# A change to a kernel

A Trainium2 kernel in raw Bass. Each change is traced through the code before it is run; then its result is given, and at the end why.

## The inputs

From the reference program:

~~~python
kernel_name = 'mk_recurrent_d1_jaxref_r4_5c8bf4'
~~~

The reference program's inputs, by name, type and shape:

~~~text
L0_attn_x: float32 [8, 512, 256]
L0_attn_W1q: float32 [256, 256]
L0_attn_b1q: float32 [256]
L0_attn_W2q: float32 [256, 256]
L0_attn_b2q: float32 [256]
L0_attn_W1k: float32 [256, 256]
L0_attn_b1k: float32 [256]
L0_attn_W2k: float32 [256, 256]
L0_attn_b2k: float32 [256]
L0_attn_W1v: float32 [256, 256]
L0_attn_b1v: float32 [256]
L0_attn_W2v: float32 [256, 256]
L0_attn_b2v: float32 [256]
L0_attn_ln_w: float32 [256]
L0_attn_ln_b: float32 [256]
L0_ffn_W1: float32 [1024, 256]
L0_ffn_b1: float32 [1024]
L0_ffn_W2: float32 [256, 1024]
L0_ffn_b2: float32 [256]
~~~

## The kernel

This version passes the check below. Parts that the changes do not touch are left out, as marked.

~~~python
import concourse.bass as bass
from concourse import mybir
from contextlib import ExitStack
FP32 = mybir.dt.float32
FP32R = mybir.dt.float32r
ALU = mybir.AluOpType
ACT = mybir.ActivationFunctionType
P = 128
B, T, C = 8, 512, 256
F = 4 * C
TT = T // P
CK = C // P
FT = F // P
# ... lines 14 to 20 stand in the diff
AT_X0 = 2
S_COLS = [T - j * P for j in range(TT)]
S_AT = [sum(S_COLS[:j]) for j in range(TT)]
COL_B1, COL_B2, COL_F1 = 0, 6, 10
ROW_B2V, ROW_F2, ROW_LNW, ROW_LNB = range(4)
WARM_UP = 9
def gated_block(nc, x, x_t, x_norm_rows, w_qkv, w1t, w2t, cols, rows, out):
    ctx = ExitStack()
    with ctx:
        def sb(name, shape, dt=FP32):
            return ctx.enter_context(nc.sbuf_tensor(name, shape, dt))
        def sem(name):
            return ctx.enter_context(nc.semaphore(name))
# ... lines 34 to 38 left out
        col = sb("col", [P, 18])
        row = sb("row", [P, 4, C])
        w = {"hi": sb("w_hi", [P, 5, CK, C], FP32R), "lo": sb("w_lo", [P, 5, CK, C], FP32R)}
        z_bias = sb("z_bias", [P, CK])
        d_weight = sb("d_weight", [P, CK])
        d_const = sb("d_const", [P, 1])
        w1q = sb("w1q", [P, CK, F], FP32R)
        w2q = sb("w2q", [P, FT, C], FP32R)
        abs_sum = sb("abs_sum", [P, 2])
# ... lines 48 to 52 left out
        gw = sb("gw", [P, TT, C])
        v32 = sb("v32", [P, TT, C])
        v = {"hi": sb("v_hi", [P, TT, C], FP32R), "lo": sb("v_lo", [P, TT, C], FP32R)}
# ... lines 56 to 61 left out
        eps, v_shift, o_ms = small[:, 0:1], small[:, 8:8 + CK + 1], small[:, 16:16 + TT]
        o_var = sb("o_var", [P, TT])
        o_rstd = sb("o_rstd", [P, TT])
        xT32 = y[:].rearrange("p t c -> p (t c)").rearrange("p (k t) -> p k t", k=CK)
        x_norm_all = xn[:].rearrange("p t c -> p (t c)")
        x_mean_all, x_rstd_all = (x_norm_all.rearrange("q (p n t) -> q n t p", n=2, t=TT)[:, n] for n in range(2))
        xT = {"hi": sb("xT_hi", [P, CK, T], FP32R), "lo": sb("xT_lo", [P, CK, T], FP32R)}
        raw_qkv = sb("raw_qkv", [P, 6, CK, C])
        g = {"hi": sb("g_hi", [P, 6, T], FP32R), "lo": sb("g_lo", [P, 6, T], FP32R)}
        r = {"hi": sb("r_hi", [P, FT, T], FP32R), "lo": sb("r_lo", [P, FT, T], FP32R)}
        z = {"hi": sb("z_hi", [P, CK, T], FP32R), "lo": sb("z_lo", [P, CK, T], FP32R)}
        e32 = sb("e32", [P, T])
        e = {"hi": sb("e_hi", [P, T], FP32R), "lo": sb("e_lo", [P, T], FP32R)}
        d = sb("d", [P, TT])
        s32 = sb("s32", [P, sum(S_COLS)])
        s = {"hi": sb("s_hi", [P, sum(S_COLS)], FP32R), "lo": sb("s_lo", [P, sum(S_COLS)], FP32R)}
# ... lines 78 to 91 stand in the diff
        qkv_loaded = [sem(f"qkv_loaded{n}") for n in range(6)]
        raw1_loaded, raw2_loaded = sem("raw1_loaded"), sem("raw2_loaded")
        ident_zero, consts_made, causal_filled = sem("ident_zero"), sem("consts_made"), sem("causal_filled")
# ... lines 95 to 101 stand in the diff
        x_stats_made, x_var_made, x_rstd_made, xn_made = (
            sem("x_stats_made"), sem("x_var_made"), sem("x_rstd_made"), sem("xn_made"))
        x0_stats_made, x0_var_made, x0_rstd_made = (
            [sem(f"{n}{h}") for h in range(2)] for n in ("x0_stats_made", "x0_var_made", "x0_rstd_made"))
        b2q_beside, wq_hi_made, wq_split, bias_read = (
            sem("b2q_beside"), sem("wq_hi_made"), sem("wq_split"), sem("bias_read"))
        less_made, more_made, w2_rest_quantized = sem("less_made"), sem("more_made"), sem("w2_rest_quantized")
        xT_summed, l1_summed, f1_summed, z_summed, d_summed, v_summed, y_summed, s_summed, o_summed = (
            sem(n) for n in ("xT_summed", "l1_summed", "f1_summed", "z_summed", "d_summed", "v_summed", "y_summed",
                             "s_summed", "o_summed"))
        l1_whole, f1_whole = sem("l1_whole"), sem("f1_whole")
        d_read, v_read, y_read, s_read, o_read = (
            sem(n) for n in ("d_read", "v_read", "y_read", "s_read", "o_read"))
        xT_loaded, x_norm_stored, x_norm_loaded = sem("xT_loaded"), sem("x_norm_stored"), sem("x_norm_loaded")
        xT_centred, xT_normalised = sem("xT_centred"), sem("xT_normalised")
        xT_hi_made, xT_split = sem("xT_hi_made"), sem("xT_split")
        g_split, r_split = sem("g_split"), sem("r_split")
        e_half, e_made, e_hi_made, e_split = sem("e_half"), sem("e_made"), sem("e_hi_made"), sem("e_split")
        z_hi_made, z_split = sem("z_hi_made"), sem("z_split")
        v_hi_made, v_split = sem("v_hi_made"), sem("v_split")
        s_hi_made, s_split = sem("s_hi_made"), sem("s_split")
        silu_made, s_made, s_gated = sem("silu_made"), sem("s_made"), sem("s_gated")
        v_shift_made, v_centred = sem("v_shift_made"), sem("v_centred")
# ... lines 125 to 132 stand in the diff
            for first, fills, read, per_batch, before in STAGES:
                if first <= at < first + fills:
                    return read, per_batch, before + at - first + 1
        block = ctx.enter_context(nc.Block())
        @block.sync
        def _(sp):
            def load_x(b):
                sp.dma_start(x_all[:, b], x[b].rearrange("(t p) c -> p t c", p=P)).then_inc(x_loaded, 16)
            def load_square(n):
                sp.dma_start(raw_qkv[:, n], w_qkv[n].rearrange("(k p) c -> p k c", p=P)).then_inc(qkv_loaded[n], 16)
            sp.dma_start(x_all[:, 0, 0:2], x[0, 0:2 * P].rearrange("(t p) c -> p t c", p=P)).then_inc(x0_loaded[0], 16)
            sp.dma_start(w2q_raw[:, :, 0:C], w_qkv[3].rearrange("(k p) c -> p k c", p=P)).then_inc(qkv_loaded[3], 16)
# ... lines 145 to 150 left out
            sp.dma_start(raw1, w1t.rearrange("(k p) f -> p k f", p=P)).then_inc(raw1_loaded, 16)
            sp.dma_start(raw2, w2t.rearrange("(f p) c -> p f c", p=P)).then_inc(raw2_loaded, 16)
            def load_xT(b):
                sp.dma_start(xT32, x_t[b].rearrange("(k p) t -> p k t", p=P)).then_inc(xT_loaded, 16)
            def spread_x_norm(b):
                sp.wait_ge(x_rstd_made, b)
                sp.dma_start(x_norm_rows[b], x_norm[:]).then_inc(x_norm_stored, 16)
                sp.wait_ge(x_norm_stored, 16 * b)
# ... lines 159 to 165 stand in the diff
                load_x(b)
            sp.wait_ge(w1_quantized, 2)
            sp.wait_ge(w2_quantized, 1)
            sp.wait_ge(w2_rest_quantized, 1)
            with sp.Fori(RAW1, B) as b:
                sp.wait_ge(x_loaded, 16 * b - 16)
                load_x(b)
            def store(b, t, tiles, ready):
                sp.wait_ge(out_made, ready)
# ... lines 175 to 187 left out
        def _(pool):
# ... lines 189 to 199 left out
            def x_rstd_of(b):
                pool.wait_ge(x_var_made, b)
                nc.gpsimd.tensor_tensor(x_rstd, x_var[:], neg_half[:], ALU.pow).then_inc(x_rstd_made, 1)
            pool.wait_ge(consts_made, 5)
            for h in range(2):
                half = slice(2 * h, 2 * h + 2)
                pool.wait_ge(x0_var_made[h], 1)
                nc.gpsimd.tensor_tensor(x_rstd[:, half], x_var[:, half], neg_half[:, half],
                                        ALU.pow).then_inc(x0_rstd_made[h], 1)
            pool.wait_ge(xn_made, TT)
            pool.wait_ge(qkv_loaded[0], 16)
            nc.gpsimd.tensor_copy(w["hi"][:, 0], raw_qkv[:, 0]).then_inc(wq_hi_made, 1)
# ... lines 212 to 217 stand in the diff
                                        ALU.add).then_inc(v_centred, 1)
            nc.gpsimd.tensor_scalar(row[:, ROW_B2V], row[:, ROW_B2V], v_shift[:, CK:CK + 1], None,
                                    ALU.add).then_inc(v_centred, 1)
            pool.wait_ge(v_centred, CK + 1)
            nc.gpsimd.tensor_copy(w["hi"][:, 4], raw_qkv[:, 5]).then_inc(w2v_hi_made, 1)
            pool.wait_ge(w2v_hi_made, 1)
# ... lines 224 to 230 stand in the diff
                pool.wait_ge(less_made, 1)
# ... lines 232 to 256 stand in the diff
                    nc.gpsimd.tensor_tensor(o_rstd[:, half], o_var[:, half], neg_half[:, half],
                                            ALU.pow).then_inc(o_rstd_made, 1)
                def offset(h):
                    half = slice(2 * h, 2 * h + 2)
                    pool.wait_ge(o_read, 4 * i + 2 * h + 2)
# ... lines 262 to 269 stand in the diff
            with pool.Fori(1, B - 1) as i:
                batch(i)
            batch(B - 1, last=True)
        @block.scalar
        def _(act):
            act.dma_start(x_all[:, 0, 2:4], x[0, 2 * P:T].rearrange("(t p) c -> p t c", p=P)).then_inc(x0_loaded[1], 16)
            act.dma_start(col[:], cols).then_inc(cols_loaded, 16)
            act.wait_ge(consts_made, 5)
            nc.scalar.activation(v_shift[:, 0:1], eps, ACT.Gelu).then_inc(gelu_loaded, 1)
            nc.scalar.copy(ones_r[:], ones[:]).then_inc(ones_rounded, 1)
            act.wait_ge(cols_loaded, 16)
            nc.scalar.copy(w2q_raw[:, :, C], col[:, COL_B2:COL_B2 + CK]).then_inc(b2q_beside, 1)
            def weight_hi(n, raw):
                act.wait_ge(qkv_loaded[raw], 16)
                nc.scalar.copy(w["hi"][:, n], raw_qkv[:, raw]).then_inc(w_hi_made, 1)
            def abs_sum1():
# ... lines 286 to 296 stand in the diff
                act.wait_ge(gelu_loaded, 1)
                for k, src in enumerate([raw_qkv[:, 5, 0], raw_qkv[:, 5, 1], row[:, ROW_B2V]]):
                    nc.scalar.activation(o_square[:, k], src, ACT.Identity, scale=-1.0 / C,
                                         accum_out=v_shift[:, k:k + 1]).then_inc(v_shift_made, 1)
            def xT_hi(b):
                act.wait_ge(f1_summed, 8 * b)
                for k in range(CK):
                    act.wait_ge(xT_normalised, CK * (b - 1) + k + 1)
                    nc.scalar.copy(xT["hi"][:, k], xT32[:, k]).then_inc(xT_hi_made, 1)
            weight_hi(1, 1)
            act.dma_start(row[:], rows.rearrange("(o r) c -> o r c", o=1).broadcast_to((P, 4, C))).then_inc(rows_loaded, 16)
# ... lines 308 to 316 stand in the diff
                    act.wait_ge(l1_summed, 6 * i + p + 1)
                    b1 = col[:, COL_B1 + m:COL_B1 + m + 1]
# ... lines 319 to 327 stand in the diff
                for k in range(CK):
# ... lines 329 to 350 stand in the diff
                    act.wait_ge(v_shift_made, CK + 1)
# ... lines 352 to 370 stand in the diff
                    silu(2, 1, 3 * i + 2)
                    silu(3, 1, 3 * i + 3)
            batch(0, first=True)
            with act.Fori(1, B - 1) as i:
                batch(i)
            batch(B - 1, last=True)
            act.wait_ge(out_made, 2 * B + 1)
            act.dma_start(out[B - 1, 3 * P:T], x_all[:, B - 1, 3]).then_inc(stored, 16)
        @block.vector
        def _(dve):
            STEPS = TT + 5
            def aggregate(stats, part, mean, var, steps, ready, made, tiles=slice(0, TT)):
                even_mean, even_sq, odd_mean, odd_sq = (stats[:, tiles, n] for n in (1, 2, 4, 5))
                part, mean, var = part[:, :, tiles], mean[:, tiles], var[:, tiles]
                dve.wait_ge(steps, ready)
                nc.vector.tensor_tensor(part[:, 0], even_mean, odd_mean, ALU.add).then_inc(steps, 1)
                nc.vector.tensor_tensor(part[:, 1], even_mean, odd_mean, ALU.subtract).then_inc(steps, 1)
# ... lines 388 to 393 left out
            def x_statistics(b, second=False):
                dve.wait_ge(x_loaded, 16 * b)
                if not second:
                    dve.wait_ge(x_norm_stored, 16 * b - 16)
                for t in range(TT):
                    nc.vector.bn_stats(x_stats[:, t], x_all[:, b, t]).then_inc(x_stats_made, 1)
                aggregate(x_stats, x_part, x_mean, x_var, x_stats_made, STEPS * (b - 1) + TT, x_var_made)
# ... lines 401 to 407 left out
            def x_normalise0():
                for h in range(2):
                    dve.wait_ge(x0_rstd_made[h], 1)
                    for t in (2 * h, 2 * h + 1):
                        nc.vector.tensor_scalar(xn[:, t], x_all[:, 0, t], x_mean[:, t:t + 1], x_rstd[:, t:t + 1],
                                                ALU.subtract, ALU.mult).then_inc(xn_made, 1)
            def xT_lo(b, src):
                for k in range(CK):
                    dve.wait_ge(xT_hi_made, 2 * b + k + 1)
                    nc.vector.tensor_tensor(xT["lo"][:, k], src[k], xT["hi"][:, k].bitcast(FP32),
                                            ALU.subtract).then_inc(xT_split, 1)
            def thresholds(n):
                dve.wait_ge(gamma_summed, n + 1)
                nc.vector.tensor_scalar(thr[:, n:n + 1], GAMMA[n], 0.5 / (C * F), 0.5 * EPS,
                                        ALU.mult, ALU.add).then_inc(thr_made, 1)
                nc.vector.tensor_scalar(neg_thr[:, n:n + 1], GAMMA[n], -0.5 / (C * F), -0.5 * EPS,
                                        ALU.mult, ALU.add).then_inc(thr_made, 1)
            def quantise(raw, quant, n, scratch, done, flagged):
                nc.vector.tensor_scalar(scratch, raw, neg_thr[:, n:n + 1], None, ALU.is_lt).then_inc(flags_made, 1)
                dve.wait_ge(flags_made, flagged)
                nc.vector.scalar_tensor_tensor(quant, raw, thr[:, n:n + 1], scratch,
# ... lines 429 to 497 stand in the diff
                        dve.wait_ge(v_centred, CK + 1)
                    nc.vector.tensor_tensor(v32[:, 2 * n:2 * n + 2],
                                            bank[(AT_V + n) % BANKS][:].rearrange("p (t c) -> p t c", t=2),
                                            row[:, ROW_B2V:ROW_B2V + 1].broadcast_to((P, 2, C)),
                                            ALU.add).then_inc(v_read, 1)
                dve.wait_ge(d_summed, i + 1)
                for t in range(TT):
# ... lines 505 to 515 stand in the diff
                    src = bank[(AT_S + j) % BANKS]
                    last_op = nc.vector.scalar_tensor_tensor(s32[:, S_AT[j]:S_AT[j] + P], src[:, 0:P], d[:, j:j + 1],
                                                             causal[:], ALU.add, ALU.mult)
                    if S_COLS[j] > P:
                        last_op = nc.vector.tensor_scalar(s32[:, S_AT[j] + P:S_AT[j] + S_COLS[j]], src[:, P:S_COLS[j]],
                                                          d[:, j:j + 1], INV_SCALE, ALU.add, ALU.mult)
                    last_op.then_inc(s_read, 1)
                def s_lo(j):
                    dve.wait_ge(s_hi_made, 4 * i + j + 1)
# ... lines 525 to 548 stand in the diff
                                            bank[at % BANKS][:, 0:tiles * C].rearrange("p (t c) -> p t c", t=tiles),
                                            row[:, ROW_F2:ROW_F2 + 1].broadcast_to((P, tiles, C)),
                                            ALU.add).then_inc(y_read, 1)
                def finish(t, tiles, n):
                    part = slice(t, t + tiles)
                    dve.wait_ge(s_made, 2 * i + (1 if t == 0 else 2))
                    dve.wait_ge(silu_made, 2 * i + n)
                    nc.vector.tensor_tensor(gw[:, part], gw[:, part], y[:, part], ALU.mult).then_inc(s_gated, 1)
                    dve.wait_ge(s_gated, 2 * i + n)
# ... lines 558 to 573 stand in the diff
                batch(i)
            batch(B - 1, last=True)
        @block.tensor
        def _(pe):
            def claim(i, at, first=False):
                read, per_batch, count = reading_of((at - BANKS) % FILLS)
                if at >= BANKS:
                    pe.wait_ge(read, per_batch * i + count)
                elif not first:
                    pe.wait_ge(read, per_batch * (i - 1) + count)
                return bank[at % BANKS]
            def transpose_x0(tiles):
                for t in tiles:
                    pe.wait_ge(xn_made, t + 1)
                    for k in range(CK):
                        last = nc.tensor.transpose(bank[AT_X0 + k][:, t * P:(t + 1) * P],
                                                   xn[:, t, k * P:(k + 1) * P], ident[:])
                        if t == TT - 1:
                            last.then_inc(xT_summed, 1)
# ... lines 593 to 595 left out
            def split_product(dst, pairs, before_low=None):
                for n, (a, b) in enumerate(pairs):
                    if before_low and n == len(pairs) - CK:
                        pe.wait_ge(*before_low)
                    last = nc.tensor.matmul(dst, a, b, start=(n == 0), stop=(n == len(pairs) - 1))
                return last
# ... lines 602 to 615 stand in the diff
            def ffn_out(i, at, tiles):
                dst = claim(i, at)
                for n, t in enumerate(tiles):
                    last = split_product(dst[:, n * C:(n + 1) * C],
# ... lines 620 to 628 stand in the diff
                        pe.wait_ge(bias_read, 1)
                    dst = claim(i, AT_L1 + p, first)
                    h = slice((m % 2) * P, (m % 2 + 1) * P)
# ... lines 632 to 652 stand in the diff
                    for t in (2 * n, 2 * n + 1):
                        done = split_product(dst[:, (t % 2) * C:(t % 2 + 1) * C],
                                             [(g[a][:, 4 + k, t * P:(t + 1) * P], w[b][:, 4, k])
                                              for a, b in FULL for k in range(CK)])
                    done.then_inc(v_summed, 1)
                if first:
# ... lines 659 to 701 stand in the diff
    from concourse.bass_utils import run_bass_kernel_spmd
    def by_partition(name):
        return np.asarray(inputs[name]).reshape(-1, P).T
# ... lines 705 to 725 left out
~~~

## The check

Each version is built for the chip and then run in the instruction-level simulator with its race detector on. The run must end, and the outputs must be finite and agree with the reference within bounds. A version can fail by a data race, a semaphore race, a deadlock, NaN or inf, wrong values, a read of memory that it has not written, or a refusal by the build. The simulator fills memory that was never written with NaN and refuses most reads of bytes that still belong to an earlier tile.

## Change 1, to the kernel above

~~~diff
--- before.py
+++ after.py
@@ -14,7 +14,7 @@
 EPS = 1e-5
 INV_SCALE = 1.0 / float((C * T) ** 0.5)
 FULL = (("hi", "hi"), ("lo", "hi"), ("hi", "lo"))
-AT_L1, AT_K, AT_V, AT_D, AT_S, AT_F1, AT_O, AT_Y0, AT_Y1 = 0, 6, 8, 10, 11, 15, 23, 27, 28
+AT_L1, AT_K, AT_V, AT_D, AT_F1, AT_S, AT_Y0, AT_Y1, AT_O, AT_Y2 = 0, 6, 8, 10, 11, 19, 23, 24, 25, 29
 FILLS, BANKS = 32, 8
 AT_NONE = (30, 31)
 ORDER = (2, 3, 0, 1, 4, 5)
@@ -78,14 +78,15 @@
         w2q_raw = sb("w2q_raw", [P, CK, C + 1])
         o_square = sb("o_square", [P, TT, C])
         bank = [ctx.enter_context(nc.psum_tensor(f"bank{n}", [P, T], FP32)) for n in range(BANKS)]
-        GAMMA = (bank[7][:, 0:1], bank[4][:, 0:1])
+        GAMMA = (bank[3][:, 0:1], bank[3][:, 1:2])
         FOLD = (bank[6], bank[7])
         FOLD_Z, FOLD_D = bank[5][:, 0:CK], bank[5][:, CK:CK + 1]
         RAW1, RAW2 = B - 4, B - 2
         raw1 = x_all[:, RAW1:RAW1 + 2].rearrange("p a t c -> p (a t c)").rearrange("p (k f) -> p k f", k=CK)
         raw2 = x_all[:, RAW2:RAW2 + 2].rearrange("p a t c -> p (a t c)").rearrange("p (f c) -> p f c", f=FT)
-        flags = s32[:, 0:F]
-        less = v32[:].rearrange("p t c -> p (t c)").rearrange("p (f c) -> p f c", c=C)
+        flags = s32[:]
+        FQ = 5
+        less = gw[:, 0:FT - FQ]
         abs_out = r["lo"][:, 0:4].rearrange("p a t -> p (a t)")
         x0_loaded = [sem(f"x0_loaded{h}") for h in range(2)]
         x_loaded, cols_loaded, rows_loaded = sem("x_loaded"), sem("cols_loaded"), sem("rows_loaded")
@@ -95,7 +96,7 @@
         ones_rounded = sem("ones_rounded")
         w_hi_made, w_split, w2v_hi_made, w2v_split = (
             sem("w_hi_made"), sem("w_split"), sem("w2v_hi_made"), sem("w2v_split"))
-        folded, fold_hi_made, fold_read = sem("folded"), sem("fold_hi_made"), sem("fold_read")
+        folded, biases_folded, fold_hi_made, fold_read = sem("folded"), sem("biases_folded"), sem("fold_hi_made"), sem("fold_read")
         abs1_summed, abs2_summed, gamma_summed, thr_made = sem("abs1_summed"), sem("abs2_summed"), sem("gamma_summed"), sem("thr_made")
         gelu_loaded = sem("gelu_loaded")
         flags_made, w1_quantized, w2_quantized = sem("flags_made"), sem("w1_quantized"), sem("w2_quantized")
@@ -125,8 +126,9 @@
         o_ms_made, o_var_made, o_rstd_made = sem("o_ms_made"), sem("o_var_made"), sem("o_rstd_made")
         out_made, stored = sem("out_made"), sem("stored")
         STAGES = ((AT_L1, 6, g_split, 6, 0), (AT_K, 2, z_split, 2, 0), (AT_V, 2, v_read, 2, 0),
-                  (AT_D, 1, d_read, TT, TT - 1), (AT_S, TT, s_read, TT, 0), (AT_F1, FT, r_split, FT, 0),
-                  (AT_O, TT, o_read, TT, 0), (AT_Y0, 1, y_read, 3, 0), (AT_Y1, 2, y_read, 3, 1))
+                  (AT_D, 1, d_read, TT, TT - 1), (AT_F1, FT, r_split, FT, 0), (AT_S, TT, s_read, TT, 0),
+                  (AT_Y0, 1, y_read, 3, 0), (AT_Y1, 1, y_read, 3, 1), (AT_O, TT, o_read, TT, 0),
+                  (AT_Y2, 1, y_read, 3, 2))
         def reading_of(at):
             if at in AT_NONE:
                 at -= BANKS
@@ -159,7 +161,6 @@
                 sp.dma_start(x_norm_all, x_norm_rows[b].rearrange("(o p) n t -> o (p n t)", o=1).broadcast_to((P, 2 * T))
                              ).then_inc(x_norm_loaded, 16)
             load_xT(1)
-            sp.wait_ge(xT_summed, CK)
             spread_x_norm(1)
             for b in range(2, RAW1):
                 sp.wait_ge(x_loaded, 16 * b - 16)
@@ -212,6 +213,7 @@
             pool.wait_ge(wq_hi_made, 1)
             nc.gpsimd.tensor_tensor(w["lo"][:, 0], raw_qkv[:, 0], w["hi"][:, 0].bitcast(FP32),
                                     ALU.subtract).then_inc(wq_split, 1)
+            x_rstd_of(1)
             pool.wait_ge(v_shift_made, CK + 1)
             for k in range(CK):
                 nc.gpsimd.tensor_scalar(raw_qkv[:, 5, k], raw_qkv[:, 5, k], v_shift[:, k:k + 1], None,
@@ -224,7 +226,7 @@
             nc.gpsimd.tensor_tensor(w["lo"][:, 4], raw_qkv[:, 5], w["hi"][:, 4].bitcast(FP32),
                                     ALU.subtract).then_inc(w2v_split, 1)
             def quantise_rest():
-                rest = slice(FT // 2, FT)
+                rest = slice(FQ, FT)
                 pool.wait_ge(thr_made, 4)
                 nc.gpsimd.tensor_scalar(less, raw2[:, rest], neg_thr[:, 1:2], None, ALU.is_lt).then_inc(less_made, 1)
                 nc.gpsimd.tensor_scalar(w2q[:, rest], raw2[:, rest], thr[:, 1:2], None, ALU.is_gt).then_inc(more_made, 1)
@@ -232,25 +234,27 @@
                 pool.wait_ge(more_made, 1)
                 nc.gpsimd.tensor_tensor(w2q[:, rest], w2q[:, rest].bitcast(FP32), less,
                                         ALU.subtract).then_inc(w2_rest_quantized, 1)
-            def xT_normalise(b):
+            def xT_normalise(b, after=None):
                 pool.wait_ge(xT_loaded, 16 * b)
                 pool.wait_ge(x_norm_loaded, 16 * b)
                 for k in range(CK):
+                    if after and k:
+                        pool.wait_ge(after, 1)
                     half = xT32[:, k].rearrange("q (t p) -> q t p", t=TT)
                     nc.gpsimd.tensor_tensor(half, half, x_mean_all, ALU.subtract).then_inc(xT_centred, 1)
                     pool.wait_ge(xT_centred, CK * (b - 1) + k + 1)
                     nc.gpsimd.tensor_tensor(half, half, x_rstd_all, ALU.mult).then_inc(xT_normalised, 1)
             def batch(i, first=False, last=False):
                 if not last:
-                    x_rstd_of(i + 1)
-                    xT_normalise(i + 1)
+                    if not first:
+                        x_rstd_of(i + 1)
+                    xT_normalise(i + 1, w1_quantized if first else None)
+                if first:
+                    pool.wait_ge(w1_quantized, 2)
+                    quantise_rest()
                 pool.wait_ge(v_hi_made, i + 1)
                 nc.gpsimd.tensor_tensor(v["lo"][:], v32[:], v["hi"][:].bitcast(FP32),
                                         ALU.subtract).then_inc(v_split, 1)
-                if first:
-                    pool.wait_ge(s_split, TT - 1)
-                    pool.wait_ge(v_split, 1)
-                    quantise_rest()
                 def o_rstd_of(h):
                     half = slice(2 * h, 2 * h + 2)
                     pool.wait_ge(o_var_made, 2 * i + h + 1)
@@ -262,8 +266,8 @@
                     nc.gpsimd.tensor_tensor(gw[:, half], gw[:, half], row[:, ROW_LNB:ROW_LNB + 1].broadcast_to((P, 2, C)),
                                             ALU.add).then_inc(s_made, 1)
                 o_rstd_of(0)
+                offset(0)
                 o_rstd_of(1)
-                offset(0)
                 offset(1)
             pool.wait_ge(rows_loaded, 16)
             batch(0, first=True)
@@ -286,11 +290,6 @@
                 act.wait_ge(raw1_loaded, 16)
                 nc.scalar.activation(abs_out, raw1.rearrange("p a b -> p (a b)"), ACT.Abs,
                                      accum_out=abs_sum[:, 0:1]).then_inc(abs1_summed, 1)
-            def abs_sum2():
-                act.wait_ge(raw2_loaded, 16)
-                act.wait_ge(abs1_summed, 1)
-                nc.scalar.activation(abs_out, raw2.rearrange("p a b -> p (a b)"), ACT.Abs,
-                                     accum_out=abs_sum[:, 1:2]).then_inc(abs2_summed, 1)
             def v_shifts():
                 act.wait_ge(qkv_loaded[5], 16)
                 act.wait_ge(rows_loaded, 16)
@@ -308,9 +307,10 @@
             for k in range(CK):
                 act.wait_ge(xT_summed, k + 1)
                 nc.scalar.copy(xT["hi"][:, k], bank[AT_X0 + k][:]).then_inc(xT_hi_made, 1)
-            act.wait_ge(folded, 1)
-            for n in range(CK):
+            def fold_hi(n):
+                act.wait_ge(folded, n + 1)
                 nc.scalar.copy(w["hi"][:, 3, n], FOLD[n][:, 0:C]).then_inc(fold_hi_made, 1)
+            fold_hi(0)
             weight_hi(2, 2)
             def batch(i, first=False, last=False):
                 for p, m in enumerate(ORDER):
@@ -319,9 +319,10 @@
                     pre = bank[(AT_L1 + p) % BANKS]
                     nc.scalar.activation(g["hi"][:, m], pre[:], ACT.Gelu, bias=b1)
                     nc.scalar.activation(pre[:], pre[:], ACT.Gelu, bias=b1).then_inc(l1_whole, 1)
-                    if first and p == 0:
+                    if first and p == 1:
+                        fold_hi(1)
                         v_shifts()
-                    if first and p == 1:
+                    if first and p == 2:
                         abs_sum1()
                 if first:
                     act.wait_ge(bias_read, 1)
@@ -329,22 +330,25 @@
                     act.wait_ge(z_summed, 2 * i + k + 1)
                     nc.scalar.activation(z["hi"][:, k], bank[(AT_K + k) % BANKS][:], ACT.Identity,
                                          bias=z_bias[:, k:k + 1]).then_inc(z_hi_made, 1)
-                if first:
-                    abs_sum2()
-                act.wait_ge(v_read, 2 * i + 2)
-                nc.scalar.copy(v["hi"][:], v32[:]).then_inc(v_hi_made, 1)
+                def v_hi():
+                    act.wait_ge(v_read, 2 * i + 2)
+                    nc.scalar.copy(v["hi"][:], v32[:]).then_inc(v_hi_made, 1)
+                if not first:
+                    v_hi()
+                for f in range(FT):
+                    act.wait_ge(f1_summed, 8 * i + f + 1)
+                    if first and f == 0:
+                        act.wait_ge(abs1_summed, 1)
+                    b1 = col[:, COL_F1 + f:COL_F1 + f + 1]
+                    pre = bank[(AT_F1 + f) % BANKS]
+                    nc.scalar.activation(r["hi"][:, f], pre[:], ACT.Relu, bias=b1)
+                    nc.scalar.activation(pre[:], pre[:], ACT.Relu, bias=b1).then_inc(f1_whole, 1)
+                    if first and f == 3:
+                        v_hi()
                 for j in range(TT):
                     act.wait_ge(s_read, 4 * i + j + 1)
                     at = slice(S_AT[j], S_AT[j] + S_COLS[j])
                     nc.scalar.copy(s["hi"][:, at], s32[:, at]).then_inc(s_hi_made, 1)
-                for f in range(FT):
-                    act.wait_ge(f1_summed, 8 * i + f + 1)
-                    if first and f == 0:
-                        act.wait_ge(abs2_summed, 1)
-                    b1 = col[:, COL_F1 + f:COL_F1 + f + 1]
-                    pre = bank[(AT_F1 + f) % BANKS]
-                    nc.scalar.activation(r["hi"][:, f], pre[:], ACT.Relu, bias=b1)
-                    nc.scalar.activation(pre[:], pre[:], ACT.Relu, bias=b1).then_inc(f1_whole, 1)
                 if not last:
                     xT_hi(i + 1)
                 if first:
@@ -352,19 +356,20 @@
                 else:
                     act.wait_ge(o_ms_made, 4 * i)
                     act.wait_ge(o_rstd_made, 2 * i)
-                for t in range(TT):
-                    act.wait_ge(o_summed, 4 * i + t + 1)
-                    nc.scalar.activation(o_square[:, t], bank[(AT_O + t) % BANKS][:, 0:C], ACT.Square, scale=C ** -0.5,
-                                         accum_out=o_ms[:, t:t + 1]).then_inc(o_ms_made, 1)
-                    if t % 2:
-                        half = slice(t - 1, t + 1)
-                        act.wait_ge(o_ms_made, 4 * i + t + 1)
-                        nc.scalar.activation(o_var[:, half], o_ms[:, half], ACT.Identity,
-                                             bias=eps).then_inc(o_var_made, 1)
+                def squares(h):
+                    half = slice(2 * h, 2 * h + 2)
+                    for t in (2 * h, 2 * h + 1):
+                        act.wait_ge(o_summed, 4 * i + t + 1)
+                        nc.scalar.activation(o_square[:, t], bank[(AT_O + t) % BANKS][:, 0:C], ACT.Square, scale=C ** -0.5,
+                                             accum_out=o_ms[:, t:t + 1]).then_inc(o_ms_made, 1)
+                    act.wait_ge(o_ms_made, 4 * i + 2 * h + 2)
+                    nc.scalar.activation(o_var[:, half], o_ms[:, half], ACT.Identity, bias=eps).then_inc(o_var_made, 1)
                 def silu(t, tiles, ready):
                     act.wait_ge(y_read, ready)
                     nc.scalar.activation(y[:, t:t + tiles], y[:, t:t + tiles], ACT.Silu).then_inc(silu_made, 1)
+                squares(0)
                 silu(0, 2, 3 * i + 1)
+                squares(1)
                 if not last:
                     silu(2, 2, 3 * i + 3)
                 else:
@@ -429,69 +434,81 @@
                                                ALU.is_gt, ALU.subtract).then_inc(done, 1)
             def quantise1(h):
                 part = slice(h * (F // 2), (h + 1) * (F // 2))
-                quantise(raw1[:, :, part], w1q[:, :, part], 0, flags.rearrange("p (k f) -> p k f", k=CK),
+                quantise(raw1[:, :, part], w1q[:, :, part], 0, flags[:, 0:F].rearrange("p (k f) -> p k f", k=CK),
                          w1_quantized, h + 1)
             def quantise2():
                 dve.wait_ge(thr_made, 4)
                 dve.wait_ge(w1_quantized, 2)
-                quantise(raw2[:, 0:FT // 2], w2q[:, 0:FT // 2], 1, flags.rearrange("p (f c) -> p f c", c=C),
+                quantise(raw2[:, 0:FQ], w2q[:, 0:FQ], 1, flags.rearrange("p (f c) -> p f c", c=C),
                          w2_quantized, 3)
             def split_weight(n, ready):
                 dve.wait_ge(w_hi_made, ready)
                 nc.vector.tensor_tensor(w["lo"][:, n], raw_qkv[:, n], w["hi"][:, n].bitcast(FP32),
                                         ALU.subtract).then_inc(w_split, 1)
+            def fold_lo(n):
+                dve.wait_ge(fold_hi_made, n + 1)
+                nc.vector.tensor_tensor(w["lo"][:, 3, n], FOLD[n][:, 0:C], w["hi"][:, 3, n].bitcast(FP32),
+                                        ALU.subtract).then_inc(fold_read, 1)
+                nc.vector.tensor_copy(d_weight[:, n:n + 1], FOLD[n][:, C:C + 1]).then_inc(fold_read, 1)
             x_statistics0()
             x_normalise0()
             split_weight(1, 1)
             xT_lo(0, [bank[AT_X0 + k][:] for k in range(CK)])
+            dve.wait_ge(biases_folded, 1)
+            nc.vector.tensor_copy(z_bias[:], FOLD_Z)
+            nc.vector.tensor_copy(d_const[:], FOLD_D).then_inc(bias_read, 1)
             x_statistics(1, second=True)
-            for n in range(CK):
-                dve.wait_ge(fold_hi_made, n + 1)
-                nc.vector.tensor_tensor(w["lo"][:, 3, n], FOLD[n][:, 0:C], w["hi"][:, 3, n].bitcast(FP32),
-                                        ALU.subtract).then_inc(fold_read, 1)
-                nc.vector.tensor_copy(d_weight[:, n:n + 1], FOLD[n][:, C:C + 1]).then_inc(fold_read, 1)
+            fold_lo(0)
             split_weight(2, 2)
             dve.wait_ge(rows_loaded, 16)
             dve.wait_ge(cols_loaded, 16)
             def batch(i, first=False, last=False):
-                if not (first or last):
-                    x_statistics(i + 1)
                 def g_lo(p):
                     m = ORDER[p]
                     dve.wait_ge(l1_whole, 6 * i + p + 1)
                     nc.vector.tensor_tensor(g["lo"][:, m], bank[(AT_L1 + p) % BANKS][:], g["hi"][:, m].bitcast(FP32),
                                             ALU.subtract).then_inc(g_split, 1)
                 if first:
-                    dve.wait_ge(fold_read, 2 * CK)
+                    dve.wait_ge(fold_read, CK)
                 dve.wait_ge(l1_whole, 6 * i + 1)
                 nc.vector.tensor_scalar(e32[:], bank[AT_L1 % BANKS][:], d_weight[:, 0:1], None,
                                         ALU.mult).then_inc(e_half, 1)
                 g_lo(0)
                 dve.wait_ge(l1_whole, 6 * i + 2)
                 dve.wait_ge(e_half, i + 1)
+                if first:
+                    fold_lo(1)
+                    dve.wait_ge(fold_read, 2 * CK)
                 nc.vector.scalar_tensor_tensor(e32[:], bank[(AT_L1 + 1) % BANKS][:], d_weight[:, 1:2], e32[:],
                                                ALU.mult, ALU.add).then_inc(e_made, 1)
                 g_lo(1)
-                if first:
-                    dve.wait_ge(folded, 2)
-                    nc.vector.tensor_copy(z_bias[:], FOLD_Z)
-                    nc.vector.tensor_copy(d_const[:], FOLD_D).then_inc(bias_read, 1)
+                if not (first or last):
+                    x_statistics(i + 1)
                 g_lo(2)
+                if first:
+                    dve.wait_ge(raw2_loaded, 16)
+                    nc.vector.tensor_reduce(abs_sum[:, 1:2], raw2.rearrange("p a b -> p (a b)"), mybir.AxisListType.X,
+                                            ALU.add, apply_absolute_value=True).then_inc(abs2_summed, 1)
+                g_lo(3)
+                g_lo(4)
+                g_lo(5)
+                if first:
+                    thresholds(0)
+                    thresholds(1)
+                    dve.wait_ge(thr_made, 4)
+                    quantise1(0)
                 dve.wait_ge(e_made, i + 1)
                 nc.vector.tensor_copy(e["hi"][:], e32[:]).then_inc(e_hi_made, 1)
                 dve.wait_ge(e_hi_made, i + 1)
                 nc.vector.tensor_tensor(e["lo"][:], e32[:], e["hi"][:].bitcast(FP32), ALU.subtract).then_inc(e_split, 1)
-                g_lo(3)
-                if first:
-                    thresholds(0)
-                    dve.wait_ge(thr_made, 2)
-                    quantise1(0)
-                g_lo(4)
-                g_lo(5)
                 for k in range(CK):
                     dve.wait_ge(z_hi_made, 2 * i + k + 1)
                     nc.vector.scalar_tensor_tensor(z["lo"][:, k], bank[(AT_K + k) % BANKS][:], z_bias[:, k:k + 1],
                                                    z["hi"][:, k].bitcast(FP32), ALU.add, ALU.subtract).then_inc(z_split, 1)
+                if first:
+                    dve.wait_ge(w1_quantized, 1)
+                    quantise1(1)
+                    dve.wait_ge(w1_quantized, 2)
                 for n in range(2):
                     dve.wait_ge(v_summed, 2 * i + n + 1)
                     if first and n == 0:
@@ -505,11 +522,6 @@
                     at = slice(t * P, (t + 1) * P)
                     nc.vector.scalar_tensor_tensor(e32[:, at], bank[AT_D % BANKS][:, at], d_const[:, 0:1],
                                                    ident[:], ALU.add, ALU.mult, accum_out=d[:, t:t + 1]).then_inc(d_read, 1)
-                if first:
-                    thresholds(1)
-                    dve.wait_ge(w1_quantized, 1)
-                    quantise1(1)
-                    dve.wait_ge(w1_quantized, 2)
                 dve.wait_ge(d_read, 4 * i + 4)
                 def s_scale(j):
                     dve.wait_ge(s_summed, 4 * i + j + 1)
@@ -525,24 +537,27 @@
                     at = slice(S_AT[j], S_AT[j] + S_COLS[j])
                     nc.vector.tensor_tensor(s["lo"][:, at], s32[:, at], s["hi"][:, at].bitcast(FP32),
                                             ALU.subtract).then_inc(s_split, 1)
+                def r_lo(f):
+                    dve.wait_ge(f1_whole, 8 * i + f + 1)
+                    nc.vector.tensor_tensor(r["lo"][:, f], bank[(AT_F1 + f) % BANKS][:], r["hi"][:, f].bitcast(FP32),
+                                            ALU.subtract).then_inc(r_split, 1)
+                for f in range(FT - 1):
+                    if first and f == 4:
+                        quantise2()
+                    r_lo(f)
+                if first:
+                    dve.wait_ge(w2_quantized, 1)
                 s_scale(0)
+                r_lo(FT - 1)
                 for j in range(1, TT):
                     s_scale(j)
                     s_lo(j - 1)
                 s_lo(TT - 1)
-                for f in range(FT):
-                    if first and f == 3:
-                        dve.wait_ge(s_split, TT)
-                        quantise2()
-                    dve.wait_ge(f1_whole, 8 * i + f + 1)
-                    nc.vector.tensor_tensor(r["lo"][:, f], bank[(AT_F1 + f) % BANKS][:], r["hi"][:, f].bitcast(FP32),
-                                            ALU.subtract).then_inc(r_split, 1)
-                if not last:
-                    xT_lo(i + 1, [xT32[:, k] for k in range(CK)])
-                for t in range(TT):
-                    dve.wait_ge(o_rstd_made, 2 * i + t // 2 + 1)
-                    nc.vector.scalar_tensor_tensor(gw[:, t], bank[(AT_O + t) % BANKS][:, 0:C], o_rstd[:, t:t + 1],
-                                                   row[:, ROW_LNW], ALU.mult, ALU.mult).then_inc(o_read, 1)
+                def o_scale(h):
+                    dve.wait_ge(o_rstd_made, 2 * i + h + 1)
+                    for t in (2 * h, 2 * h + 1):
+                        nc.vector.scalar_tensor_tensor(gw[:, t], bank[(AT_O + t) % BANKS][:, 0:C], o_rstd[:, t:t + 1],
+                                                       row[:, ROW_LNW], ALU.mult, ALU.mult).then_inc(o_read, 1)
                 def y_bias(at, t, tiles, ready):
                     dve.wait_ge(y_summed, ready)
                     nc.vector.tensor_tensor(y[:, t:t + tiles],
@@ -558,16 +573,23 @@
                     nc.vector.tensor_tensor(x_all[:, i, part], x_all[:, i, part], gw[:, part],
                                             ALU.add).then_inc(out_made, 1)
                 if not last:
+                    xT_lo(i + 1, [xT32[:, k] for k in range(CK)])
                     dve.wait_ge(xT_split, 2 * i + 4)
-                y_bias(AT_Y0, 0, 2, 3 * i + 1)
-                y_bias(AT_Y1, 2, 1, 3 * i + 2)
-                finish(0, 2, 1)
-                if not last:
-                    y_bias(AT_Y1 + 1, 3, 1, 3 * i + 3)
+                    y_bias(AT_Y0, 0, 2, 3 * i + 1)
+                    y_bias(AT_Y1, 2, 1, 3 * i + 2)
+                    o_scale(0)
+                    y_bias(AT_Y2, 3, 1, 3 * i + 3)
+                    o_scale(1)
+                    finish(0, 2, 1)
                     finish(2, 2, 2)
                 else:
+                    y_bias(AT_Y0, 0, 2, 3 * i + 1)
+                    o_scale(0)
+                    y_bias(AT_Y1, 2, 1, 3 * i + 2)
+                    o_scale(1)
+                    finish(0, 2, 1)
+                    y_bias(AT_Y2, 3, 1, 3 * i + 3)
                     finish(2, 1, 2)
-                    y_bias(AT_Y1 + 1, 3, 1, 3 * i + 3)
                     finish(3, 1, 3)
             batch(0, first=True)
             with dve.Fori(1, B - 1) as i:
@@ -602,14 +624,14 @@
             w2qT, w2kT = w2q_raw, raw_qkv[:, 4]
             b2q, b2k = col[:, COL_B2:COL_B2 + CK], col[:, COL_B2 + CK:COL_B2 + 2 * CK]
             def fold_weights(n):
-                return split_product(FOLD[n][:, 0:C + 1],
-                                     [(w2kT[:, k, n * P:(n + 1) * P], w2qT[:, k]) for k in range(CK)])
+                split_product(FOLD[n][:, 0:C + 1], [(w2kT[:, k, n * P:(n + 1) * P], w2qT[:, k])
+                                                    for k in range(CK)]).then_inc(folded, 1)
             def fold_biases():
                 for n in range(CK):
                     split_product(FOLD_Z[:, n:n + 1], [(w2qT[:, k, n * P:(n + 1) * P], b2k[:, k:k + 1])
                                                        for k in range(CK)])
                 split_product(FOLD_D, [(b2q[:, k:k + 1].broadcast_to((P, P)), b2k[:, k:k + 1])
-                                       for k in range(CK)]).then_inc(folded, 1)
+                                       for k in range(CK)]).then_inc(biases_folded, 1)
             def sum_partitions(n, summed):
                 pe.wait_ge(summed, 1)
                 nc.tensor.matmul(GAMMA[n], ones[:], abs_sum[:, n:n + 1], start=True, stop=True).then_inc(gamma_summed, 1)
@@ -620,9 +642,11 @@
                                          [(r[part][:, f, t * P:(t + 1) * P], w2q[:, f])
                                           for part in ("lo", "hi") for f in range(FT)])
                 last.then_inc(y_summed, 1)
-            def batch(i, first=False):
+            def batch(i, first=False, last=False):
                 pe.wait_ge(xT_hi_made, 2 * i + 2)
                 for p, m in enumerate(ORDER):
+                    if first and p == 2:
+                        fold_weights(1)
                     if first and p % 2 == 0:
                         pe.wait_ge(*((w_split, 1), (wq_split, 1), (w_split, 2))[p // 2])
                     if first and p == 5:
@@ -632,21 +656,18 @@
                     split_product(dst[:], [(w[a][:, m // 2, k, h], xT[b][:, k])
                                            for a, b in FULL for k in range(CK)],
                                   (xT_split, 2 * i + 2) if p == 0 else None).then_inc(l1_summed, 1)
-                    if first and p == 3:
-                        fold_biases()
                 if first:
                     pe.wait_ge(fold_read, 2 * CK)
-                    sum_partitions(0, abs1_summed)
                 pe.wait_ge(g_split, 6 * i + 2)
                 for n in range(CK):
-                    if first and n == 1:
-                        pe.wait_ge(thr_made, 2)
                     dst = claim(i, AT_K + n, first)
                     h = slice(n * P, (n + 1) * P)
                     split_product(dst[:], [(w[a][:, 3, k, h], g[b][:, 2 + k])
                                            for a, b in FULL for k in range(CK)]).then_inc(z_summed, 1)
                 pe.wait_ge(g_split, 6 * i + 6)
                 if first:
+                    sum_partitions(0, abs1_summed)
+                    sum_partitions(1, abs2_summed)
                     pe.wait_ge(w2v_split, 1)
                 for n in range(2):
                     dst = claim(i, AT_V + n)
@@ -659,43 +680,48 @@
                     pe.wait_ge(ones_rounded, 1)
                 pe.wait_ge(e_split, i + 1)
                 split_product(claim(i, AT_D)[:], [(ones_r[:], e[part][:]) for part in ("lo", "hi")]).then_inc(d_summed, 1)
-                if first:
-                    sum_partitions(1, abs2_summed)
-                pe.wait_ge(z_split, 2 * i + 2)
-                for j in range(TT):
-                    if first and j == 1:
+                for f in range(FT):
+                    if first and f == 0:
                         pe.wait_ge(thr_made, 4)
-                    dst = claim(i, AT_S + j)
-                    split_product(dst[:, 0:S_COLS[j]], [(z[a][:, k, j * P:(j + 1) * P], g[b][:, k, j * P:T])
-                                                        for a, b in FULL for k in range(CK)]).then_inc(s_summed, 1)
-                for f in range(FT):
                     if first and f % (FT // 2) == 0:
                         pe.wait_ge(w1_quantized, 2 * f // FT + 1)
                     dst = claim(i, AT_F1 + f)
                     split_product(dst[:], [(w1q[:, k, f * P:(f + 1) * P], xT[part][:, k])
                                            for part in ("lo", "hi") for k in range(CK)]).then_inc(f1_summed, 1)
-                pe.wait_ge(v_split, i + 1)
-                for t in range(TT):
-                    pe.wait_ge(s_split, 4 * i + t + 1)
-                    dst = claim(i, AT_O + t)
-                    split_product(dst[:, 0:C], [(s[a][:, S_AT[j] + (t - j) * P:S_AT[j] + (t - j + 1) * P], v[b][:, j])
-                                                for a, b in FULL for j in range(t + 1)]).then_inc(o_summed, 1)
+                pe.wait_ge(z_split, 2 * i + 2)
+                for j in range(TT):
+                    dst = claim(i, AT_S + j)
+                    split_product(dst[:, 0:S_COLS[j]], [(z[a][:, k, j * P:(j + 1) * P], g[b][:, k, j * P:T])
+                                                        for a, b in FULL for k in range(CK)]).then_inc(s_summed, 1)
+                def weighted_sums():
+                    pe.wait_ge(v_split, i + 1)
+                    for t in range(TT):
+                        pe.wait_ge(s_split, 4 * i + t + 1)
+                        dst = claim(i, AT_O + t)
+                        split_product(dst[:, 0:C], [(s[a][:, S_AT[j] + (t - j) * P:S_AT[j] + (t - j + 1) * P], v[b][:, j])
+                                                    for a, b in FULL for j in range(t + 1)]).then_inc(o_summed, 1)
                 pe.wait_ge(r_split, 8 * i + 8)
                 if first:
                     pe.wait_ge(w2_quantized, 1)
                     pe.wait_ge(w2_rest_quantized, 1)
                 ffn_out(i, AT_Y0, (0, 1))
+                if last:
+                    weighted_sums()
                 ffn_out(i, AT_Y1, (2,))
-                ffn_out(i, AT_Y1 + 1, (3,))
+                if not last:
+                    weighted_sums()
+                ffn_out(i, AT_Y2, (3,))
             pe.wait_ge(qkv_loaded[3], 16)
+            pe.wait_ge(cols_loaded, 16)
+            fold_biases()
+            transpose_x0(range(TT))
             pe.wait_ge(qkv_loaded[4], 16)
             pe.wait_ge(b2q_beside, 1)
             fold_weights(0)
-            transpose_x0(range(TT))
-            fold_weights(1).then_inc(folded, 1)
             batch(0, first=True)
-            with pe.Fori(1, B) as i:
+            with pe.Fori(1, B - 1) as i:
                 batch(i)
+            batch(B - 1, last=True)
 def kernel(**inputs):
     import numpy as np
     import concourse.bacc as bacc
~~~

### Trace

1. The diff, in order.
 - `AT_*` and `STAGES` are renumbered: F1 11-18, S 19-22, Y0 23, Y1 24, O 25-28, Y2 29.
 - `GAMMA` moves from banks 7 and 4 to columns 0 and 1 of bank 3.
 - `flags` becomes all of s32. `FQ = 5` is new, and `less` moves from v32 to `gw[:, 0:3]`.
 - The semaphore `biases_folded` is new.
 - SP drops `wait_ge(xT_summed, CK)`.
 - Pool: `x_rstd_of(1)`, `quantise_rest` and `offset(0)` come earlier, and `xT_normalise` gains `after`.
 - ACT: `abs_sum2` goes, folds are split, F1 precedes S, `v_hi` comes late in batch 0, and squares are split by half.
 - DVE: a `tensor_reduce` for abs2, both thresholds after `g_lo(5)`, and reordered quantising, r, s, y and o.
 - PE: `fold_biases` first, `fold_weights(1)` at p=2, both `sum_partitions` together, F1 before S, `weighted_sums` between Y parts.

2. Bank table. `claim` on fill `at` waits for the reader of fill `at - 8`. F1 fills 11, 12, 13 follow L1 p=3, 4, 5 (g_split 4, 5, 6). Fills 14, 15 follow z_split 1, 2; 16, 17 follow v_read 1, 2; 18 follows d_read 3+1=4. S 19-22 follow r_split 1-4. Y0, Y1 and O 25, 26 follow r_split 5-8. O 27, 28 and Y2 29 follow s_read 1, 2, 3. In the next batch fill 0 follows Y1 (y_read 2), 1-4 follow o_read 1-4, 5 follows y_read 3, 6 maps 30→22 (s_read 4), and 7 maps 31→23 (y_read 1). DVE emits Y0, Y1, Y2 in that order in both branches, so the counts match.

3. Does the lost `xT_summed` wait let the x_norm broadcast overwrite xn, which the transposes read? `spread_x_norm(1)` waits `x_rstd_made` 1. Pool raises it after `x_var_made` 1, and DVE's `x_statistics(1, second=True)` stands after `xT_lo(0, ...)`, which waits `xT_hi_made` 2. ACT makes those only after `xT_summed` 1 and 2. The order survives through that chain.

4. Folds. `fold_biases` reads w2q_raw columns 0:C and col; `qkv_loaded[3]` and `cols_loaded` are waited just above it. `biases_folded` rises once, and DVE waits 1 before reading bank 5. L1 p=5 shares bank 5; the wait is at the unchanged `if first and p == 5`, with `pe.wait_ge(bias_read, 1)`. `fold_weights(1)` fills bank 7, which is free until K; K waits `fold_read` 4. DVE reaches 4 through `fold_lo(0)` and `fold_lo(1)`, and the latter waits `fold_hi_made` 2. ACT gives that after p=1, when PE is already at p=2, so there is no cycle.

5. Scratch sizes. s32 has 512+384+256+128 = 1280 columns = 5*256, which fits `raw2[:, 0:FQ]`. `flags[:, 0:F]` is 1024 = 2*512. `less` is three rows of C, as is `raw2[:, 5:8]`. Reuse of s32: `s_scale(0)` waits `w2_quantized` 1. Reuse of gw: PE waits `w2_rest_quantized` before `weighted_sums`, and `o_scale` depends on o_summed through ACT and Pool. Both are ordered.

6. abs2. `tensor_reduce` reads raw2 after `raw2_loaded` 16 and writes `abs_sum[:, 1:2]`; input and output are both SBUF, legal on VectorE. The full 2048 values per partition enter it. x_all slots 6 and 7 are reloaded only after all three quantise semaphores. ACT's abs1 scratch, r_lo, is written before ACT's F1, and DVE's `r_lo` needs `f1_whole`.

7. Deadlock in batch 0? PE takes L1, K, then `g_split` 6, both sums, V, D, F1. DVE does `g_lo(0..5)`, thresholds, `quantise1(0)`, e, z_lo, `quantise1(1)`, v, d. Thresholds need only the sums, which need nothing after `g_lo(5)`. D needs e_split, made after `quantise1(0)`. F1 f=4 needs `w1_quantized` 2, made before v_read. ACT's `v_hi` at f=3 needs v_read 2, which DVE makes before r_lo. `s_scale(0)` before `r_lo(7)` needs s_summed 1, whose claim needs r_split 1. All advance.

8. Deadlock at the tail? Middle batch, i=3: PE gives Y0, Y1, O 0-3, Y2. ACT `squares(0)` needs o_summed 14, and `silu(0)` needs y_read 10, which DVE makes before `o_scale(0)`. Pool `offset(0)` needs o_read 14 from `o_scale(0)`, then makes o_rstd 8 for `o_scale(1)`. In the last batch, i=7, PE emits Y0, O, Y1, Y2 and DVE consumes Y0, `o_scale(0)`, Y1, `o_scale(1)`, Y2. No cycle there.

9. Reused tiles across batches. ACT's `silu(2, 2, 3*i + 3)` orders the next r_hi writes after Y2, and `squares` orders the next v_hi and s_hi writes after O. Y's alias xT32 is protected by DVE's `xT_split` wait 2i+4 before y_bias.

10. Bank 3 and GAMMA. At the sums, L1 p=3 in bank 3 has been read (`g_split` 6), and F1 f=0, also bank 3, waits `thr_made` 4. Is anything unordered between the two sums themselves? PE runs `sum_partitions(0, abs1_summed)` then `sum_partitions(1, abs2_summed)`. Both inputs are already complete at `g_split` 6: abs1 precedes ACT's p=3 and abs2 precedes DVE's `g_lo(3)`. The second matmul therefore follows with no wait on DVE.

11. On DVE, `thresholds(0)` waits `gamma_summed` 1 and reads `GAMMA[0]`, bank 3 column 0, partitions 0-127. That value is reached by the first matmul alone, so it says nothing of the second, which writes bank 3 column 1 on the same partitions. The only later tie is `thresholds(1)` with `gamma_summed` 2. So a TensorE write and a VectorE read of one bank and all four quadrants are unordered. The Trainium skill's PSUM page states that such a pair collides even at disjoint columns and that guarding is by bank and quadrant, not address. The former banks 7 and 4 kept these two apart.

12. Does the second start flag spoil column 0? The same page says it clears bits over the bank and leaves data, so the threshold value itself stays finite and right. The fault is one of ordering only.

13. Forecast: counts, reuse and progress close everywhere else traced. The `thresholds(0)` read against the second gamma matmul in bank 3 is the one open pair, unordered on every schedule though short in time. A bank conflict is the likely first report; what leaves room for a pass is that the columns are disjoint.

Verdict before the run: it fails with a data race (chance of passing: 40 in 100).

### Result

The version failed with a data race.

~~~text
PsumBankConflict: PSUM bank conflict (core 0): DVE READ(bank3) and the earlier PE WRITE(bank3) both use PSUM bank 3, partitions 0-31, and nothing orders them: the earlier instruction is PE instruction #77 and engine DVE is only synchronized with PE instructions through #76.
Prior Instruction I-1221 :  PE Matmult wait:S[abs2_summed]>=1 out=[dt.float32@bank3_set+1:[[512, 128], [1, 1]]] in=[dt.float32@abs_sum_set+1:[[2, 128], [1, 1]], dt.float32@ones_set:[[128, 128], [1, 128]]] start_tensor_calc=True stop_tensor_calc=True tile_size=(128, 128) tile_position=(0, 0)  update:S[gamma_summed]++1
Current Instruction I-692 : DVE TensorScalarPtr wait:S[gamma_summed]>=1 out=[dt.float32@thr_set:[[2, 128], [1, 1]]] in=[dt.float32@bank3_set:[[512, 128], [1, 1]], 0.0000019073486328125, 0.000005] op0=AluOpType.mult reverse0=False op1=AluOpType.add reverse1=False apply_transpose=False is_tensor_scalar_addr=False is_scalar_tensor_tensor=False is_tensor_tensor_scan=False negate_second_output=False  update:S[thr_made]++1
~~~

## Trying a fix

Step 11 found it: PE instruction #77 is the second gamma matmul, which waits `abs2_summed`; I-692 is `thresholds(0)`, whose `gamma_summed` wait of 1 reaches only #76. The shared `GAMMA` bank 3 requires both increments before either read.

~~~diff
--- before.py
+++ after.py
@@ -423,5 +423,5 @@
                                             ALU.subtract).then_inc(xT_split, 1)
             def thresholds(n):
-                dve.wait_ge(gamma_summed, n + 1)
+                dve.wait_ge(gamma_summed, 2)
                 nc.vector.tensor_scalar(thr[:, n:n + 1], GAMMA[n], 0.5 / (C * F), 0.5 * EPS,
                                         ALU.mult, ALU.add).then_inc(thr_made, 1)
~~~

With a count of 2, both bank 3 writes precede both DVE reads, and `thr_made` 4 still holds back F1. No cycle arises: `abs2_summed` is raised before `g_lo(3)`, and PE issues both sums back to back after `g_split` 6. The second start flag leaves column 0's data in place, as with the columns of `FOLD_Z`. The remaining risk is a fault in the reordered folds or tail that the early stop hid; a pass is likely. Chance of passing: 85 in 100.

The patched version passed the check.

The run confirms that nothing else stopped the check; the patched version was not run on a chip. The patch cures the fault and gives up only the overlap of the first threshold read with the second sum. The try's "requires both increments before either read" is too strong: a PE wait on `thr_made` 2 before the second sum would also order the pair, as the kernel before the change had it.

## Why change 1 failed

The rule is the one that the Trainium skill's PSUM page gives: TensorE and VectorE may not be in one bank and quadrant together, even at disjoint columns.

The `n + 1` wait also stands in the kernel before the change. There `GAMMA` lay in banks 7 and 4, and `pe.wait_ge(thr_made, 2)` held PE until `thresholds(0)` had read, before the second sum was issued.

A run on a chip can go wrong: the page measures error 1004 and wrong data for colliding reads. Whether these two short accesses would overlap there is not run.

The trace in hindsight. The forecast of the trace was right. Steps 10 and 11 decided it, and both hold.

Step 12 is false in "so the threshold value itself stays finite and right": the start flag does leave data alone, but the PSUM page says colliding reads mostly return wrong data.

Step 13 is false in "what leaves room for a pass is that the columns are disjoint": the page cited in step 11 measures the collision at disjoint columns too.

The patched version, which differs by the one wait, passed, so the simulator found no second fault in what steps 3 to 9 examine.

To carry over. When two PSUM results share a bank and quadrant, check that the read of the first and the matmul that writes the second are ordered one way or the other: the reader waits for that matmul, or the matmul waits for the read. A semaphore count that covers only the reader's own column does not guard the bank.
